# Reordering the sort prologue and table decode across engines: early one-hots and bias split, late overflow flag, ratios in two parts, second table copied by ScalarE, decode in two parts

A Trainium2 kernel in raw Bass, reviewed for correctness before it was run.

## The reference

~~~python
import numpy as np
import jax
import jax.numpy as jnp
def _softmax(x, axis=-1):
    return jax.nn.softmax(x, axis=axis)
def _gelu(x):
    return jax.nn.gelu(x, approximate=True)
def _silu(x):
    return jax.nn.silu(x)
def _sigmoid(x):
    return jax.nn.sigmoid(x)
def _layernorm(x, axis=-1, eps=1e-05):
    m = jnp.mean(x, axis=axis, keepdims=True)
    v = jnp.var(x, axis=axis, keepdims=True)
    return (x - m) / jnp.sqrt(v + eps)
def _scatter_add(tgt, idx, src, axis=0):
    return tgt.at[idx].add(src)
def _segment_sum(src, seg, n):
    return jax.ops.segment_sum(src, seg, n)
kernel_name = 'mk_gnn_resnorm_d1_gnn_r64_0eac73'
def setup_inputs(seed: int=0):
    np.random.seed(seed)
    _w = jnp.asarray
    def _rec_inputs():
        import jax
        import jax.numpy as jnp
        _gk = jax.random.key(seed)
        x = -0.000202 + 1 * jax.random.normal(jax.random.fold_in(_gk, 1), (100000, 128), jnp.float32)
        src = jax.random.randint(jax.random.fold_in(_gk, 2), (50000,), 0, 100000, jnp.int32)
        dst = jnp.minimum((100000 * jax.random.uniform(jax.random.fold_in(_gk, 3), (50000,)) ** 2.0).astype(jnp.int32), 99999)
        _o = jnp.argsort(dst, stable=True)
        src = src[_o]
        dst = dst[_o]
        return (x, src, dst)
    x, src, dst = _rec_inputs()
    def _L0_gnn_setup():
        import jax, jax.numpy as jnp
        import numpy as np
        N_NODES = 50000
        N_EDGES = 12500
        IN_CH = 128
        OUT_CH = 128
        key = jax.random.key(seed)
        k1, k2, k3, k4 = jax.random.split(key, 4)
        x = jax.random.normal(k1, (N_NODES, IN_CH), dtype=jnp.float32)
        edge_index = jax.random.randint(k2, (2, N_EDGES), 0, N_NODES, dtype=jnp.int64)
        W = jax.random.normal(k3, (OUT_CH, IN_CH), dtype=jnp.float32) / np.sqrt(IN_CH)
        b = jax.random.normal(k4, (OUT_CH,), dtype=jnp.float32) * 0.01
        agg_weight = jnp.ones((1,), dtype=jnp.float32)
        return {'x': x, 'edge_index': edge_index, 'W': W, 'b': b, 'agg_weight': agg_weight}
    _L0_gnn_all = _L0_gnn_setup()
    _L0_gnn_in = {k: v for k, v in _L0_gnn_all.items() if k in ('W', 'b', 'agg_weight')}
    del _L0_gnn_all
    return {'x': x, 'src': src, 'dst': dst, 'L0_gnn_W': _L0_gnn_in['W'], 'L0_gnn_b': _L0_gnn_in['b'], 'L0_gnn_agg_weight': _L0_gnn_in['agg_weight']}
def reference(x, src, dst, L0_gnn_W, L0_gnn_b, L0_gnn_agg_weight):
    import jax
    import jax.numpy as jnp
    def _L0_gnn_ref(x, edge_index, W, b, agg_weight):
        import jax, jax.numpy as jnp
        import numpy as np
        N_NODES = 50000
        N_EDGES = 12500
        IN_CH = 128
        OUT_CH = 128
        row, col = (edge_index[0], edge_index[1])
        messages = jnp.einsum('ei,oi->eo', x[col], W) + b
        out = jax.ops.segment_sum(messages * agg_weight, row, num_segments=x.shape[0])
        return out
    edge_index = jnp.stack([src, dst])
    x = _layernorm(x + _L0_gnn_ref(x, edge_index, L0_gnn_W, L0_gnn_b, L0_gnn_agg_weight), axis=-1)
    return x
_drawn_inputs = setup_inputs
def setup_inputs(seed=0):
    import zlib
    import numpy as np
    out = dict(_drawn_inputs(seed))
    spreads = {}
    factors = {'L0_gnn_b': 8.0}
    for name, (base, spread) in spreads.items():
        noise = np.random.default_rng([zlib.crc32(name.encode()), seed]).standard_normal(out[name].shape)
        drawn = base * np.exp(spread * noise) if base else spread * noise
        out[name] = jnp.asarray(drawn.astype(out[name].dtype))
    for name, factor in factors.items():
        out[name] = (out[name] * factor).astype(out[name].dtype)
    return out
~~~

## The kernel before

This version passed the check below.

Parts that the change does not touch are left out, as marked.

~~~python
import concourse.bass as bass
from concourse import mybir
from contextlib import ExitStack
def gnn_resnorm_kernel(nc, x, src, dst, W, b, agg_weight, hi_scratch, out, most=128):
    f32, i32 = mybir.dt.float32, mybir.dt.int32
    bf16, f16 = mybir.dt.bfloat16, mybir.dt.float16
    ALU, ACT, AX = mybir.AluOpType, mybir.ActivationFunctionType, mybir.AxisListType.X
    P = 128
    N, D = x.shape
    E = src.shape[0]
    GN = 4 * P
    G = N // GN
    PL = (N - G * GN) // 4
    GA = G + 1
    NP = GA // 2
    NB = 5 * NP
    TAIL = 64
    FIRST = [-(-2 * GN * k // 5) for k in range(6)]
    WIN = [(FIRST[k] - TAIL) % GN for k in range(5)]
    WIDTH = [FIRST[k + 1] - FIRST[k] + TAIL for k in range(5)]
    SW = max(WIDTH) + max(WIDTH) % 2
    TAIL_FROM = 2 * GN - 5 * TAIL
    LO = 16
    LO_BITS = 4
    HI = 64
    NS = HI * LO // 2
    C = -(-E // P)
    BC = 16
    B = -(-C // BC)
    CA = B * BC
    KB = 4
    PAD = 1 << 17
    FULL = 1 << 30
    RING = 8
    R = 4
    RX = 8
    EPS = 1e-5
    assert NS >= NB and 1 << LO_BITS == LO and CA <= KB * P and GA % R == 0 and GN == 512 and NB <= 512 and N <= 1 << 17
    ctx = ExitStack()
    with ctx:
        def sb(name, shape, dt=f32):
            return ctx.enter_context(nc.sbuf_tensor(name, shape, dt))
        def sem(name):
            return ctx.enter_context(nc.semaphore(name))
        def at_least(eng, s, count):
            if not isinstance(count, int) or count > 0:
                eng.wait_ge(s, count)
# ... lines 48 to 114 left out
        with ExitStack() as sorting:
            def sort_sb(name, shape, dt):
                return sorting.enter_context(nc.sbuf_tensor(name, shape, dt))
# ... lines 118 to 152 left out
        bank = [ctx.enter_context(nc.psum_tensor(f"bank{i}", [P, 512], f32)) for i in range(8)]
        TABLES = bank[0:2]
        PREFIX = bank[2:4]
        SORT = bank[4:6]
        SAME = bank[6:8]
        AGG, OUT, DEG = bank[0:2], bank[2:4] + bank[6:8], bank[4:6]
# ... lines 159 to 167 left out
        s_cols = sem("s_cols")
        s_cvt = sem("s_cvt")
        s_hilo = sem("s_hilo")
        s_scratch = sem("s_scratch")
        s_ohk = sem("s_ohk")
        s_hist = sem("s_hist")
        s_excess = sem("s_excess")
        s_excess_row = sem("s_excess_row")
        s_spill = sem("s_spill")
        s_spilled = sem("s_spilled")
        s_origin = sem("s_origin")
        s_zero = sem("s_zero")
        s_mx = sem("s_mx")
        s_mxT = sem("s_mxT")
        s_over = sem("s_over")
        s_hrow = [sem(f"s_hrow{i}") for i in range(2)]
        s_hiT = sem("s_hiT")
        s_prefix = sem("s_prefix")
        s_bnow = sem("s_bnow")
        s_same = sem("s_same")
        s_samec = sem("s_samec")
        s_q = sem("s_q")
        s_own = sem("s_own")
        s_place_at = sem("s_place_at")
        s_beyond = sem("s_beyond")
        s_slot = sem("s_slot")
        s_oh = sem("s_oh")
        s_oh2 = sem("s_oh2")
        s_place = sem("s_place")
        s_clean = sem("s_clean")
        s_dec = sem("s_dec")
        s_idx = sem("s_idx")
        s_g0 = [sem(f"s_g0_{i}") for i in range(RX // 2)]
        s_g12 = [sem(f"s_g12_{i}") for i in range(RX // 2)]
        s_g34 = [sem(f"s_g34_{i}") for i in range(RX // 2)]
        s_x = [sem(f"s_x{i}") for i in range(R)]
        s_st = [sem(f"s_st{i}") for i in range(R)]
        s_sel = sem("s_sel")
        s_agg = sem("s_agg")
        s_aggc = sem("s_aggc")
        s_out = sem("s_out")
        s_h = sem("s_h")
        s_stats = sem("s_stats")
# ... lines 211 to 257 left out
        SPAN = 4
# ... lines 259 to 261 left out
        def _(sp):
# ... lines 263 to 273 left out
            sp.dma_start(w_sb[:], W).then_inc(s_w, 16)
            sp.dma_start(b_bc[:], b.rearrange("(o d) -> o d", o=1).broadcast_to([P, D])).then_inc(s_w, 16)
            sp.dma_start(aw[:], agg_weight.rearrange("(o d) -> o d", o=1).broadcast_to([P, 1])).then_inc(s_w, 16)
            sp.wait_ge(s_rows, 1)
            sp.dma_start(hi_scratch.rearrange("(k r p) -> r k p", r=P, p=P), hi_rows[:]).then_inc(s_scratch, 16)
            sp.wait_ge(s_scratch, 16)
            def load_rows(k):
                at_least(sp, s_hiT, k - 1)
                sp.dma_start(hi_row[:, k % 2], hi_scratch[k * (BC * P):(k + 1) * (BC * P)].rearrange(
                    "(o n) -> o n", o=1).broadcast_to([P, BC * P])).then_inc(s_hrow[k % 2], 16)
            load_rows(0)
            load_rows(1)
            sp.wait_ge(s_excess, 1)
            sp.dma_start(excess_row[:].rearrange("o (h c) -> o h c", h=HI), excess[:]).then_inc(s_excess_row, 16)
            sp.wait_ge(s_spill, 2)
            sp.dma_start(spilled[:], spill_row[:, 0:NS].rearrange("o (h c) -> o h c", h=HI)).then_inc(s_spilled, 16)
            for k in range(2, B):
                load_rows(k)
            sp.wait_ge(s_over, 1)
            flag = sp.value_load(over[0:1, 0:1], min_val=0, max_val=1)
            with sp.If(flag):
# ... lines 295 to 307 left out
            with sp.Else():
                sp.wait_ge(s_place, C)
                def load(g, u, n, pair, m, mn):
                    at_least(sp, s_h, g - R + 1)
                    if isinstance(g, int) and g == G:
                        sp.dma_start(xt[0:PL, u], x[G * GN:N, :].rearrange("(p j) d -> p j d", j=4)).then_inc(s_x[u], 16)
                    else:
                        sp.dma_start(xt[:, u], x[bass.ds(g * GN, GN), :].rearrange("(p j) d -> p j d", j=4)
                                     ).then_inc(s_x[u], 16)
                def store(g, u, n, pair, m, mn):
                    sp.wait_ge(s_y, 4 * g + 4)
                    if isinstance(g, int) and g == G:
                        sp.dma_start(out[G * GN:N, :].rearrange("(p j) d -> p j d", j=4), y[0:PL, u]).then_inc(s_st[u], 16)
                    else:
                        sp.dma_start(out[bass.ds(g * GN, GN), :].rearrange("(p j) d -> p j d", j=4), y[:, u]
# ... lines 323 to 327 left out
        def _(pool):
# ... lines 329 to 350 left out
            nc.gpsimd.memset(before_now[:], 0.0).then_inc(s_const, 1)
            nc.gpsimd.memset(b3[:], 0.0).then_inc(s_const, 1)
            pool.wait_ge(s_const, 13)
            pool.wait_ge(s_cvt, 6)
            nc.gpsimd.tensor_copy(src_idx[:], src_col[:]).then_inc(z_init, 1)
            nc.gpsimd.tensor_copy(dst_idx[:], dst_col[:]).then_inc(z_init, 1)
            nc.gpsimd.memset(xg[:], 0.0).then_inc(s_clean, 1)
            pool.wait_ge(s_over, 1)
            flag = pool.value_load(over[0:1, 0:1], min_val=0, max_val=1)
            last_node = pool.to_reg(N - 1)
            with pool.If(flag):
                pool.wait_ge(s_place, C)
                nc.gpsimd.memset(xg1[:], 0.0).then_inc(z_init, 1)
                nc.gpsimd.memset(hg[:], 0.0).then_inc(z_init, 1)
# ... lines 365 to 382 left out
            with pool.Else():
                pool.wait_ge(s_clean, 1)
                def gather(g, u, n, pair, m, mn):
                    if u % 2 == 0:
                        pool.wait_ge(s_idx, pair + 1)
                        pool.nop(nofuse=True)
                    for k, landed in ((0, s_g0), (1, s_g12), (2, s_g12)) if u % 2 == 0 else ((3, s_g34), (4, s_g34)):
                        nc.gpsimd.indirect_dma_start(
                            out=xg[:, m, k], out_offset=None, in_=x,
                            in_offset=bass.IndirectOffsetOnAxis(ap=now[:, m, k, 0:1], axis=0)).then_inc(landed[m], 16)
                rounds(pool, [(gather, 0)])
        @block.tensor
        def _(pe):
            pe.wait_ge(s_const, 4)
            pe.wait_ge(s_w, 48)
            nc.tensor.transpose(bank[7][:, 0:P], w_sb[:], ident[:]).then_inc(s_cols, 1)
            def turn_rows(to, rows):
                for k in range(KB):
                    last = nc.tensor.transpose(to[:, k * P:(k + 1) * P], rows[:, k, :], ident[:])
                last.then_inc(s_cols, 1)
            pe.wait_ge(s_rows, 3)
            turn_rows(bank[1], turn[:, 1])
            turn_rows(bank[2], turn[:, 2])
            for k in range(B):
                pe.wait_ge(s_ohk, k + 1)
                for i in range(BC):
                    last = nc.tensor.matmul(SORT[0][0:HI, 0:LO], oh_hi[:, k, i], oh_lo[:, k, i],
                                            start=(k == 0 and i == 0), stop=(k == B - 1 and i == BC - 1),
                                            skip_group_check=True)
            last.then_inc(s_hist, 1)
            pe.wait_ge(s_rows, 7)
            turn_rows(bank[0], turn[:, 0])
            turn_rows(bank[3], word1[:].bitcast(f32))
            turn_rows(bank[2], word2[:].bitcast(f32))
            turn_rows(bank[6], turn[:, 3])
            turn_rows(bank[1], turn[:, 4])
            pe.wait_ge(s_mx, 1)
            nc.tensor.transpose(SORT[1][0:1, 0:HI], most_hi[:], ident[0:HI, 0:HI]).then_inc(s_mxT, 1)
            pe.wait_ge(s_zero, 1)
            pe.wait_ge(s_cvt, 6)
            def count(k, q, place_some):
                hot = lambda i: oh_hiT[:, q, i * P:(i + 1) * P]
                def prefix():
                    at_least(pe, s_bnow, k - 1)
                    for i in range(BC):
                        left = BC - i
                        nc.tensor.matmul(PREFIX[q][0:HI, (i + 1) * LO:(BC + 1) * LO].rearrange("h (c l) -> h c l", l=LO),
                                         oh_hi[:, k, i], oh_lo[:, k, i].unsqueeze(1).broadcast_to([P, left, LO]),
                                         start=(i == 0), stop=False, skip_group_check=True)
                    if k:
                        pe.wait_ge(s_bnow, k)
                        carried = before_now[:, 1 - q, BC * LO:(BC + 1) * LO]
                    else:
                        pe.wait_ge(s_origin, 2)
                        carried = origin[:]
                    nc.tensor.matmul(PREFIX[q][0:HI, 0:(BC + 1) * LO].rearrange("h (c l) -> h c l", l=LO),
                                     ident_bf[:, 0:HI], carried.unsqueeze(1).broadcast_to([P, BC + 1, LO]),
                                     start=False, stop=True, skip_group_check=True).then_inc(s_prefix, 1)
                def same(c):
                    at_least(pe, s_samec, k * 4 + (c - 1))
                    nc.tensor.matmul(SAME[c % 2][:], ident_bf[:], not_earlier[:].rearrange("p c e -> p (c e)"),
                                     start=True, stop=False, skip_group_check=True)
                    for j in range(4):
                        last = nc.tensor.matmul(SAME[c % 2][:, j * P:(j + 1) * P], hot(4 * c + j), hot(4 * c + j),
                                                start=False, stop=True, skip_group_check=True)
                    last.then_inc(s_same, 1)
                def add(c):
                    pe.wait_ge(s_samec, k * 4 + (c + 1))
                    for j in range(4):
                        i = 4 * c + j
                        ranks = SORT[q][:, i * LO:(i + 1) * LO]
                        nc.tensor.matmul(ranks, hot(i), before_now[:, q, i * LO:(i + 1) * LO], start=True, stop=False,
                                         skip_group_check=True)
                        last = nc.tensor.matmul(ranks, same_hi[:, c % 2, j], oh_lo[:, k, i], start=False, stop=True,
                                                skip_group_check=True)
                    return last
                prefix()
                pe.wait_ge(s_hiT, k + 1)
                same(0)
                same(1)
                place_some(0, 4)
                pe.wait_ge(s_bnow, k + 1)
                at_least(pe, s_own, k - 1)
                add(0)
                same(2)
                add(1)
                same(3)
                place_some(4, 8)
                add(2)
                add(3).then_inc(s_q, 1)
                place_some(8, BC)
            def place(k, q, lo, hi):
                for i in range(lo, hi):
                    pe.wait_ge(s_oh, k * (2 * BC) + (2 * i + 2))
                    pe.wait_ge(s_oh2, k * BC + (i + 1))
                    for w, hot in ((0, oh_s1[:, i % RING]), (1, oh_s2[:, i % RING])):
                        last = nc.tensor.matmul(TABLES[w][:, 0:NB], hot, oh_t[:, i % RING], start=(k == 0 and i == 0),
                                                stop=False, skip_group_check=True)
                    last.then_inc(s_place, 1)
            lagging(count, place)
            pe.wait_ge(s_over, 1)
            flag = pe.value_load(over[0:1, 0:1], min_val=0, max_val=1)
            with pe.If(flag):
                pe.wait_ge(s_dec, 2)
                with pe.Fori(0, C) as c:
                    pe.wait_ge(z_xg, 16 * c + 16)
                    nc.tensor.transpose(pT, xg1[:], ident[:]).then_inc(z_pT, 1)
                    pe.wait_ge(z_xgT, 2 * c + 2)
                    nc.tensor.matmul(pR, ones[:], diag[:], start=True, stop=True)
                    nc.tensor.matmul(pM, xgT[:], wT[:], start=True, stop=True).then_inc(z_msg_ps, 1)
                    pe.wait_ge(z_msg, c + 1)
                    pe.wait_ge(z_eq, c + 1)
                    nc.tensor.matmul(pC, eq[:], msg[:], start=True, stop=True).then_inc(z_comb, 1)
            with pe.Else():
                pe.wait_ge(s_dec, 2)
                def aggregate(g, u, n, pair, m, mn):
                    last_group = isinstance(g, int) and g == GA - 1
                    h, q = u // 2, u % 2
                    if q == 0:
                        parts = [(m, h, 0, TAIL, WIDTH[0]), (m, h, 1, 0, WIDTH[1]), (m, h, 2, 0, GN - WIN[2])]
                        pe.wait_ge(s_g0[m], 16 * mn + 16)
                        pe.wait_ge(s_g12[m], 32 * mn + 32)
                        pe.wait_ge(s_sel, 5 * pair + 3)
                    else:
                        parts = [(m, h, 2, GN - WIN[2], WIDTH[2]), (m, h, 3, 0, WIDTH[3]), (m, h, 4, 0, WIDTH[4])]
                        pe.wait_ge(s_g34[m], 32 * mn + 32)
                        if last_group:
                            pe.wait_ge(s_sel, 5 * pair + 5)
                        else:
                            m1 = (m + 1) % (RX // 2)
                            parts.append((m1, 1 - h, 0, 0, TAIL))
                            pe.wait_ge(s_g0[m1], 16 * mn + (32 if m1 == 0 else 16))
                            pe.wait_ge(s_sel, 5 * pair + 6)
                    at_least(pe, s_aggc, 2 * g - 2)
                    for of_deg in (False, True):
                        for i, (ring, half, k, lo, hi) in enumerate(parts):
                            at = (WIN[k] + lo) % GN
                            if of_deg:
                                last = nc.tensor.matmul(DEG[q][:, at:at + hi - lo], ones_deg[:], selh[:, half, k, lo:hi],
                                                        start=(i == 0), stop=(i == len(parts) - 1), skip_group_check=True)
                            else:
                                nc.tensor.matmul(AGG[q][:, at:at + hi - lo], xg[:, ring, k], sel[:, half, k, lo:hi],
                                                 start=(i == 0), stop=(i == len(parts) - 1), skip_group_check=True)
                    last.then_inc(s_agg, 1)
                def project(g, u, n, pair, m, mn):
                    pe.wait_ge(s_aggc, 2 * g + 2)
                    at_least(pe, s_h, g - 3)
# ... lines 530 to 539 left out
        def _(dve):
# ... lines 541 to 545 left out
            V = nc.vector
            LSR, LSL, AND, OR, XOR = (ALU.logical_shift_right, ALU.logical_shift_left, ALU.bitwise_and,
# ... lines 548 to 572 left out
            for k in range(B):
                cols = slice(k * BC, (k + 1) * BC)
                V.tensor_tensor(oh_lo[:, k], lo_col[:, cols].unsqueeze(2).broadcast_to([P, BC, LO]),
                                iota_hi[:, 0:LO].unsqueeze(1).broadcast_to([P, BC, LO]), ALU.is_equal)
                V.tensor_tensor(oh_hi[:, k], hi_col[:, cols].unsqueeze(2).broadcast_to([P, BC, HI]),
                                iota_hi[:].unsqueeze(1).broadcast_to([P, BC, HI]), ALU.is_equal).then_inc(s_ohk, 1)
            dve.wait_ge(s_dst, 48)
            V.tensor_scalar(e2[:], dst_rows[:], 4, 16, LSR, LSL)
            after(V.tensor_scalar(e0[:], pos[:], 16, None, LSL))
            V.tensor_scalar(word1[:], e2[:], FULL, None, OR)
            V.tensor_scalar(e1[:], dst_rows[:], 15, 25, AND, LSL)
            after(V.tensor_scalar(e0[:], e0[:], FULL, None, OR))
            V.tensor_tensor(word2[:], e0[:], e1[:], OR).then_inc(s_rows, 1)
            V.tensor_copy(turn[:, 3], src_rows[:]).then_inc(s_rows, 1)
            V.tensor_copy(turn[:, 4], dst_rows[:]).then_inc(s_rows, 1)
            V.tensor_copy(ident_bf[:], ident[:])
            V.tensor_scalar(not_earlier[:], later[:].unsqueeze(1).broadcast_to([P, 4, P]), -1.0, None, ALU.add
                            ).then_inc(s_zero, 1)
            V.memset(spill_row[:, 0:1], 0.0).then_inc(s_spill, 1)
            dve.wait_ge(s_cvt, 6)
            after(V.reciprocal(ratio_col[:], w1_col[:]))
            V.tensor_tensor(ratio_col[:], w2_col[:], ratio_col[:], ALU.mult).then_inc(s_zero, 1)
            dve.wait_ge(s_hist, 1)
            after(V.tensor_copy(counts[:], SORT[0][0:HI, 0:LO]))
            heads, tails = (counts[:].rearrange("h (c two) -> h c two", two=2)[:, :, i] for i in range(2))
            V.scalar_tensor_tensor(excess[:], heads, -float(P), tails, ALU.add, ALU.add).then_inc(s_excess, 1)
            dve.wait_ge(s_excess_row, 16)
            V.tensor_tensor_scan(spill_row[:, 1:NS + 1], excess_row[:], zero_row[:], 0.0, ALU.add, ALU.max
                                 ).then_inc(s_spill, 1)
            dve.wait_ge(s_spilled, 16)
            origins = origin[0:HI].rearrange("h (c two) -> h c two", two=2)
            V.tensor_copy(origins[:, :, 0], spilled[:]).then_inc(s_origin, 1)
            V.tensor_tensor(origins[:, :, 1], spilled[:], heads, ALU.add).then_inc(s_origin, 1)
            after(V.tensor_tensor(head_end[:], spilled[:], heads, ALU.add))
            V.tensor_reduce(most_hi[:], head_end[:], AX, ALU.max).then_inc(s_mx, 1)
            def rank(k, q, hots_some):
                dve.wait_ge(s_hrow[q], 16 * (k // 2) + 16)
                at_least(dve, s_q, k - 1)
                V.tensor_scalar(oh_hiT[:, q], hi_row[:, q], part[:], None, ALU.is_equal).then_inc(s_hiT, 1)
                hots_some(0, BC)
                dve.wait_ge(s_q, k + 1)
                V.tensor_tensor(own[:], SORT[q][:, 0:BC * LO].rearrange("p (c l) -> p c l", l=LO),
                                oh_lo[:, k], ALU.mult).then_inc(s_own, 1)
                dve.wait_ge(s_own, k + 1)
                V.tensor_reduce(place_at[:], own[:], AX, ALU.add).then_inc(s_place_at, 1)
                dve.wait_ge(s_place_at, k + 1)
                V.tensor_scalar(beyond[:], place_at[:], float(P), None, ALU.is_ge).then_inc(s_beyond, 1)
                dve.wait_ge(s_beyond, k + 1)
                V.scalar_tensor_tensor(slot[:, q], beyond[:], -float(P), place_at[:], ALU.mult, ALU.add).then_inc(s_slot, 1)
                V.tensor_tensor(t_now[:, q], beyond[:], t_col[:, k * BC:(k + 1) * BC], ALU.add).then_inc(s_slot, 1)
            def spread(k, q, lo, hi):
                dve.wait_ge(s_slot, 2 * k + 2)
                for i in range(lo, hi):
                    at_least(dve, s_place, k * BC + (i - RING + 1))
                    V.tensor_scalar(oh_s1[:, i % RING], iota_nb[:, 0:P], slot[:, q, i:i + 1],
                                    w1_col[:, k * BC + i:k * BC + i + 1], ALU.is_equal, ALU.mult).then_inc(s_oh, 1)
                    V.tensor_scalar(oh_t[:, i % RING], iota_nb[:], t_now[:, q, i:i + 1], None, ALU.is_equal).then_inc(s_oh, 1)
            dve.wait_ge(s_mxT, 1)
            after(V.tensor_reduce(most_all[:], SORT[1][0:1, 0:HI], AX, ALU.max))
            V.tensor_scalar(over[:], most_all[:], float(most), None, ALU.is_gt).then_inc(s_over, 1)
            lagging(rank, spread)
            after(V.tensor_copy(b_parts[:, 0], b_bc[0:3]))
            after(V.tensor_tensor(b_res[:], b_bc[0:3], b_parts[:, 0], ALU.subtract))
            after(V.tensor_copy(b_parts[:, 1], b_res[:]))
            after(V.tensor_tensor(b_acc[:], b_res[:], b_parts[:, 1], ALU.subtract))
            after(V.tensor_copy(b_parts[:, 2], b_acc[:]))
            after(V.tensor_scalar(b_acc[:], b_parts[:, 0], ident[0:3, 0:1], None, ALU.mult))
            after(V.scalar_tensor_tensor(b_res[:], b_parts[:, 1], ident[0:3, 1:2], b_acc[:], ALU.mult, ALU.add))
            after(V.scalar_tensor_tensor(b3[0:3], b_parts[:, 2], ident[0:3, 2:3], b_res[:], ALU.mult, ALU.add))
            dve.wait_ge(s_place, C)
            V.tensor_copy(tab1, TABLES[0][:, 0:NB]).then_inc(s_dec, 1)
            V.tensor_copy(tab2, TABLES[1][:, 0:NB]).then_inc(s_dec, 1)
            dve.wait_ge(s_dec, 2)
            i1, i2 = tab1.bitcast(i32), tab2.bitcast(i32)
            V.tensor_scalar(emp, i1, FULL, FULL, XOR, AND)
            V.tensor_scalar(low4, i2, 15 << 25, 25, AND, LSR)
            after(V.tensor_scalar(tabi[:], i1, 8191 << 16, 12, AND, LSR))
            after(V.tensor_tensor(low4, low4, tabi[:], OR))
            after(V.tensor_scalar(tabi[:], emp, 30, None, LSR))
            after(V.scalar_tensor_tensor(table[:, :, 0], tabi[:], part[:], low4, ALU.mult, ALU.add))
            after(V.tensor_scalar(emp, emp, 20, None, LSR))
            after(V.tensor_scalar(tabq[:], i2, (GN - 1) << 16, 16, AND, LSR))
            after(V.tensor_tensor(table[:, :, 1], tabq[:], emp, OR))
            flag = dve.value_load(over[0:1, 0:1], min_val=0, max_val=1)
            with dve.If(flag):
                dve.wait_ge(z_init, 4)
                after(V.tensor_scalar(baw[:], b_bc[:], aw[:], None, ALU.mult))
                with dve.Fori(0, C) as c:
                    mine = src_col[:, bass.ds(c, 1)]
                    V.tensor_copy(now_dst[:], dst_idx[:, bass.ds(c, 1)]).then_inc(z_now, 1)
                    V.tensor_copy(now_src[:], src_idx[:, bass.ds(c, 1)]).then_inc(z_now, 1)
                    dve.wait_ge(z_pT, c + 1)
                    V.tensor_copy(xgT[:], pT).then_inc(z_xgT, 1)
                    V.tensor_scalar(diag[:], ident[:], mine, None, ALU.mult).then_inc(z_xgT, 1)
                    dve.wait_ge(z_msg_ps, c + 1)
                    V.scalar_tensor_tensor(msg[:], pM, aw[:], baw[:], ALU.mult, ALU.add).then_inc(z_msg, 1)
                    V.tensor_scalar(eq[:], pR, mine, None, ALU.is_equal).then_inc(z_eq, 1)
                    dve.wait_ge(z_eq, c + 1)
                    V.scalar_tensor_tensor(junk[:], eq[:], 1.0, earlier[:], ALU.mult, ALU.mult,
                                           accum_out=cnt[:]).then_inc(z_cnt, 1)
                    dve.wait_ge(z_cnt, 3 * c + 1)
                    V.tensor_scalar(skip[:], cnt[:], 1.0, float(1 << 20), ALU.min, ALU.mult).then_inc(z_cnt, 1)
                    dve.wait_ge(z_cnt, 3 * c + 2)
                    V.tensor_tensor(widx[:], skip[:], mine, ALU.add).then_inc(z_cnt, 1)
                    dve.wait_ge(z_comb, c + 1)
                    dve.wait_ge(z_hg, 16 * c + 16)
                    dve.wait_ge(z_cnt, 3 * c + 3)
                    V.tensor_tensor(msg[:], pC, hg[:], ALU.add).then_inc(z_hnew, 1)
                def layernorm(p, g):
                    dve.wait_ge(z_h, 16 * g + 16)
                    hh, qq = h[0:p, 0], xt[0:p, 0]
                    V.tensor_reduce(st[0:p, 0, :], hh, AX, ALU.add).then_inc(z_var, 1)
                    dve.wait_ge(z_var, 5 * g + 1)
                    V.tensor_scalar(st[0:p, 1, :], st[0:p, 0, :], 1.0 / D, None, ALU.mult).then_inc(z_var, 1)
                    dve.wait_ge(z_var, 5 * g + 2)
                    V.tensor_tensor(hh, hh, st[0:p, 1, :].unsqueeze(2).broadcast_to([p, 4, D]), ALU.subtract
                                    ).then_inc(z_var, 1)
                    dve.wait_ge(z_var, 5 * g + 3)
                    V.tensor_tensor(qq, hh, hh, ALU.mult).then_inc(z_sq, 1)
                    dve.wait_ge(z_sq, g + 1)
                    V.tensor_reduce(st[0:p, 2, :], qq, AX, ALU.add).then_inc(z_var, 1)
                    dve.wait_ge(z_var, 5 * g + 4)
                    V.tensor_scalar(st[0:p, 0, :], st[0:p, 2, :], 1.0 / D, EPS, ALU.mult, ALU.add).then_inc(z_var, 1)
                    dve.wait_ge(z_std, 2 * g + 1)
                    V.reciprocal(st[0:p, 2, :], st[0:p, 3, :]).then_inc(z_std, 1)
                    dve.wait_ge(z_std, 2 * g + 2)
                    V.tensor_tensor(hh, hh, st[0:p, 2, :].unsqueeze(2).broadcast_to([p, 4, D]), ALU.mult
                                    ).then_inc(z_norm, 1)
                with dve.Fori(0, G) as g:
                    layernorm(P, g)
                layernorm(PL, G)
            with dve.Else():
                def fetch(g, u, n, pair, m, mn):
                    if u % 2 == 0:
                        at_least(dve, s_agg, g - (RX - 2))
                        V.tensor_copy(now[:, m].rearrange("p k w -> p (k w)"),
                                      table[:, bass.ds(pair * 5, 5)].rearrange("p k w -> p (k w)")).then_inc(s_idx, 1)
                def select(g, u, n, pair, m, mn):
                    if u % 2 == 0:
                        dve.wait_ge(s_idx, pair + 1)
                        at_least(dve, s_agg, g - (R - 2))
                    for k in (0, 1, 2) if u % 2 == 0 else (3, 4):
                        V.tensor_scalar(sel[:, u // 2, k, 0:WIDTH[k]], iota_win[:, WIN[k]:WIN[k] + WIDTH[k]],
                                        now[:, m, k, 1:2], None, ALU.is_equal).then_inc(s_sel, 1)
                def add_x(g, u, n, pair, m, mn):
                    dve.wait_ge(s_out, g + 1)
                    dve.wait_ge(s_x[u], 16 * n + 16)
                    at_least(dve, s_y, 4 * g - 4 * R + 4)
                    V.scalar_tensor_tensor(h[:, u].rearrange("p j d -> p (j d)"), OUT[u][:], aw[:],
                                           xt[:, u].rearrange("p j d -> p (j d)"), ALU.mult, ALU.add).then_inc(s_h, 1)
                def moments(g, u, n, pair, m, mn):
                    dve.wait_ge(s_h, g + 1)
                    for j in range(4):
                        V.bn_stats(stats[:, u, j], h[:, u, j]).then_inc(s_stats, 1)
                def combine(g, u, n, pair, m, mn):
                    dve.wait_ge(s_stats, 4 * g + 4)
                    dve.nop(nofuse=True)
                    for j in range(4):
                        V.bn_aggr(mv[:, u, j], stats[:, u, j]).then_inc(s_mv, 1)
                def invert(g, u, n, pair, m, mn):
                    dve.wait_ge(s_std, g + 1)
                    V.reciprocal(rstd[:, u], std[:, u]).then_inc(s_rstd, 1)
                def recentre(g, u, n, pair, m, mn):
                    dve.wait_ge(s_rstd, 2 * g + 1)
                    V.scalar_tensor_tensor(shift[:, u], mv[:, u, :, 0], -1.0, rstd[:, u], ALU.mult, ALU.mult
# ... lines 738 to 741 left out
        def _(act):
            act.wait_ge(s_cols, 1)
            nc.scalar.copy(wT[:], bank[7][:, 0:P]).then_inc(s_cvt, 1)
            for turned_back, (column, turned) in enumerate(((t_col, bank[0]), (w1_col, bank[3]), (w2_col, bank[2]),
                                                            (src_col, bank[6]), (dst_col, bank[1]))):
                act.wait_ge(s_cols, 4 + turned_back)
                nc.scalar.copy(column[:], turned[:]).then_inc(s_cvt, 1)
            def clip(k, q, scale_some):
                act.wait_ge(s_prefix, k + 1)
                at_least(act, s_q, k - 1)
                nc.scalar.copy(before_now[0:HI, q], PREFIX[q][0:HI, 0:(BC + 1) * LO]).then_inc(s_bnow, 1)
                def same(c):
                    act.wait_ge(s_same, k * 4 + (c + 1))
                    nc.scalar.activation(same_hi[:, c % 2].rearrange("p j e -> p (j e)"), SAME[c % 2][:], ACT.Relu
                                         ).then_inc(s_samec, 1)
                scale_some(0, 4)
                same(0)
                same(1)
                scale_some(4, 8)
                same(2)
                same(3)
                scale_some(8, BC)
            def second_word(k, q, lo, hi):
                for i in range(lo, hi):
                    act.wait_ge(s_oh, k * (2 * BC) + (2 * i + 1))
                    at_least(act, s_place, k * BC + (i - RING + 1))
                    nc.scalar.activation(oh_s2[:, i % RING], oh_s1[:, i % RING], ACT.Copy, scale=ratio_col[:, k * BC + i:k * BC + i + 1]
                                         ).then_inc(s_oh2, 1)
            act.wait_ge(s_zero, 2)
            lagging(clip, second_word)
            act.wait_ge(s_over, 1)
            flag = act.value_load(over[0:1, 0:1], min_val=0, max_val=1)
            with act.If(flag):
                def root(p, g):
                    act.wait_ge(z_var, 5 * g + 5)
                    nc.scalar.activation(st[0:p, 3, :], st[0:p, 0, :], ACT.Sqrt).then_inc(z_std, 1)
                with act.Fori(0, G) as g:
                    root(P, g)
                root(PL, G)
            with act.Else():
                def keep_sums(g, u, n, pair, m, mn):
                    act.wait_ge(s_agg, g + 1)
                    at_least(act, s_out, g - 1)
                    nc.scalar.copy(aggT[:, u % 2], AGG[u % 2][:]).then_inc(s_aggc, 1)
                    nc.scalar.copy(deg[:, u % 2], DEG[u % 2][:]).then_inc(s_aggc, 1)
                def spread_of(g, u, n, pair, m, mn):
                    act.wait_ge(s_mv, 4 * g + 4)
                    nc.scalar.activation(std[:, u], mv[:, u, :, 1], ACT.Sqrt, bias=eps[:]).then_inc(s_std, 1)
                def normalise(g, u, n, pair, m, mn):
                    act.wait_ge(s_rstd, 2 * g + 2)
                    at_least(act, s_st[u], 16 * n)
                    for j in range(4):
                        nc.scalar.activation(y[:, u, j], h[:, u, j], ACT.Identity, bias=shift[:, u, j:j + 1],
                                             scale=rstd[:, u, j:j + 1]).then_inc(s_y, 1)
                rounds(act, [(keep_sums, 0), (spread_of, 2), (normalise, 3)])
_INS = ['x', 'src', 'dst', 'L0_gnn_W', 'L0_gnn_b', 'L0_gnn_agg_weight']
def kernel(**inputs):
# ... lines 799 to 804 left out
    for name in _INS:
        a = _np.ascontiguousarray(inputs[name])
        arrays[f"in_{name}"] = a
        args.append(nc.dram_tensor(f"in_{name}", a.shape, _mybir.dt.from_np(a.dtype), kind="ExternalInput").ap())
    slots = 4 * 128 * 128
    args.append(nc.dram_tensor("hi_scratch", (slots,), _mybir.dt.bfloat16, kind="Internal").ap())
    args.append(nc.dram_tensor("out_0", inputs['x'].shape, _mybir.dt.float32, kind="ExternalOutput").ap())
# ... lines 812 to 815 left out
~~~

## The change

The change shortens the serial start of the kernel and the hand-over from edge sorting to aggregation. The first two transposed one-hots, the first two SAME products and the bias split are moved into time that VectorE and TensorE spent waiting. The overflow flag and most of the weight ratios move into batch 1. At the hand-over ScalarE copies the second table while VectorE copies the first, and only the first 20 table columns are decoded before the first four index sets are published.

~~~diff
--- before.py
+++ after.py
@@ -179,8 +179,11 @@
         s_zero = sem("s_zero")
         s_mx = sem("s_mx")
         s_mxT = sem("s_mxT")
         s_over = sem("s_over")
+        s_ratio = sem("s_ratio")
+        s_dec1 = sem("s_dec1")
+        s_dec2 = sem("s_dec2")
         s_hrow = [sem(f"s_hrow{i}") for i in range(2)]
         s_hiT = sem("s_hiT")
         s_prefix = sem("s_prefix")
         s_bnow = sem("s_bnow")
@@ -194,9 +197,8 @@
         s_oh = sem("s_oh")
         s_oh2 = sem("s_oh2")
         s_place = sem("s_place")
         s_clean = sem("s_clean")
-        s_dec = sem("s_dec")
         s_idx = sem("s_idx")
         s_g0 = [sem(f"s_g0_{i}") for i in range(RX // 2)]
         s_g12 = [sem(f"s_g12_{i}") for i in range(RX // 2)]
         s_g34 = [sem(f"s_g34_{i}") for i in range(RX // 2)]
@@ -415,10 +417,8 @@
             turn_rows(bank[3], word1[:].bitcast(f32))
             turn_rows(bank[2], word2[:].bitcast(f32))
             turn_rows(bank[6], turn[:, 3])
             turn_rows(bank[1], turn[:, 4])
-            pe.wait_ge(s_mx, 1)
-            nc.tensor.transpose(SORT[1][0:1, 0:HI], most_hi[:], ident[0:HI, 0:HI]).then_inc(s_mxT, 1)
             pe.wait_ge(s_zero, 1)
             pe.wait_ge(s_cvt, 6)
             def count(k, q, place_some):
                 hot = lambda i: oh_hiT[:, q, i * P:(i + 1) * P]
@@ -455,15 +455,22 @@
                                          skip_group_check=True)
                         last = nc.tensor.matmul(ranks, same_hi[:, c % 2, j], oh_lo[:, k, i], start=False, stop=True,
                                                 skip_group_check=True)
                     return last
-                prefix()
+                if k:
+                    prefix()
                 pe.wait_ge(s_hiT, k + 1)
                 same(0)
                 same(1)
+                if k == 0:
+                    prefix()
+                    pe.wait_ge(s_mx, 1)
+                    nc.tensor.transpose(SORT[1][0:1, 0:HI], most_hi[:], ident[0:HI, 0:HI]).then_inc(s_mxT, 1)
                 place_some(0, 4)
                 pe.wait_ge(s_bnow, k + 1)
                 at_least(pe, s_own, k - 1)
+                if k == 1:
+                    pe.wait_ge(s_over, 1)
                 add(0)
                 same(2)
                 add(1)
                 same(3)
@@ -482,9 +489,10 @@
             lagging(count, place)
             pe.wait_ge(s_over, 1)
             flag = pe.value_load(over[0:1, 0:1], min_val=0, max_val=1)
             with pe.If(flag):
-                pe.wait_ge(s_dec, 2)
+                pe.wait_ge(s_dec1, 1)
+                pe.wait_ge(s_dec2, 1)
                 with pe.Fori(0, C) as c:
                     pe.wait_ge(z_xg, 16 * c + 16)
                     nc.tensor.transpose(pT, xg1[:], ident[:]).then_inc(z_pT, 1)
                     pe.wait_ge(z_xgT, 2 * c + 2)
@@ -493,9 +501,10 @@
                     pe.wait_ge(z_msg, c + 1)
                     pe.wait_ge(z_eq, c + 1)
                     nc.tensor.matmul(pC, eq[:], msg[:], start=True, stop=True).then_inc(z_comb, 1)
             with pe.Else():
-                pe.wait_ge(s_dec, 2)
+                pe.wait_ge(s_dec1, 1)
+                pe.wait_ge(s_dec2, 1)
                 def aggregate(g, u, n, pair, m, mn):
                     last_group = isinstance(g, int) and g == GA - 1
                     h, q = u // 2, u % 2
                     if q == 0:
@@ -588,29 +597,51 @@
             V.tensor_copy(ident_bf[:], ident[:])
             V.tensor_scalar(not_earlier[:], later[:].unsqueeze(1).broadcast_to([P, 4, P]), -1.0, None, ALU.add
                             ).then_inc(s_zero, 1)
             V.memset(spill_row[:, 0:1], 0.0).then_inc(s_spill, 1)
-            dve.wait_ge(s_cvt, 6)
-            after(V.reciprocal(ratio_col[:], w1_col[:]))
-            V.tensor_tensor(ratio_col[:], w2_col[:], ratio_col[:], ALU.mult).then_inc(s_zero, 1)
+            def first_hots(k):
+                dve.wait_ge(s_hrow[k], 16)
+                V.tensor_scalar(oh_hiT[:, k], hi_row[:, k], part[:], None, ALU.is_equal).then_inc(s_hiT, 1)
+            first_hots(0)
+            first_hots(1)
             dve.wait_ge(s_hist, 1)
             after(V.tensor_copy(counts[:], SORT[0][0:HI, 0:LO]))
             heads, tails = (counts[:].rearrange("h (c two) -> h c two", two=2)[:, :, i] for i in range(2))
             V.scalar_tensor_tensor(excess[:], heads, -float(P), tails, ALU.add, ALU.add).then_inc(s_excess, 1)
+            after(V.tensor_copy(b_parts[:, 0], b_bc[0:3]))
+            after(V.tensor_tensor(b_res[:], b_bc[0:3], b_parts[:, 0], ALU.subtract))
+            after(V.tensor_copy(b_parts[:, 1], b_res[:]))
+            after(V.tensor_tensor(b_acc[:], b_res[:], b_parts[:, 1], ALU.subtract))
+            after(V.tensor_copy(b_parts[:, 2], b_acc[:]))
+            after(V.tensor_scalar(b_acc[:], b_parts[:, 0], ident[0:3, 0:1], None, ALU.mult))
+            after(V.scalar_tensor_tensor(b_res[:], b_parts[:, 1], ident[0:3, 1:2], b_acc[:], ALU.mult, ALU.add))
+            after(V.scalar_tensor_tensor(b3[0:3], b_parts[:, 2], ident[0:3, 2:3], b_res[:], ALU.mult, ALU.add))
             dve.wait_ge(s_excess_row, 16)
             V.tensor_tensor_scan(spill_row[:, 1:NS + 1], excess_row[:], zero_row[:], 0.0, ALU.add, ALU.max
                                  ).then_inc(s_spill, 1)
+            dve.wait_ge(s_cvt, 6)
+            early = 4 * BC
+            after(V.reciprocal(ratio_col[:, 0:early], w1_col[:, 0:early]))
+            V.tensor_tensor(ratio_col[:, 0:early], w2_col[:, 0:early], ratio_col[:, 0:early], ALU.mult).then_inc(s_ratio, 1)
             dve.wait_ge(s_spilled, 16)
             origins = origin[0:HI].rearrange("h (c two) -> h c two", two=2)
             V.tensor_copy(origins[:, :, 0], spilled[:]).then_inc(s_origin, 1)
             V.tensor_tensor(origins[:, :, 1], spilled[:], heads, ALU.add).then_inc(s_origin, 1)
             after(V.tensor_tensor(head_end[:], spilled[:], heads, ALU.add))
             V.tensor_reduce(most_hi[:], head_end[:], AX, ALU.max).then_inc(s_mx, 1)
             def rank(k, q, hots_some):
-                dve.wait_ge(s_hrow[q], 16 * (k // 2) + 16)
-                at_least(dve, s_q, k - 1)
-                V.tensor_scalar(oh_hiT[:, q], hi_row[:, q], part[:], None, ALU.is_equal).then_inc(s_hiT, 1)
+                if k > 1:
+                    dve.wait_ge(s_hrow[q], 16 * (k // 2) + 16)
+                    dve.wait_ge(s_q, k - 1)
+                    V.tensor_scalar(oh_hiT[:, q], hi_row[:, q], part[:], None, ALU.is_equal).then_inc(s_hiT, 1)
                 hots_some(0, BC)
+                if k == 1:
+                    after(V.reciprocal(ratio_col[:, early:], w1_col[:, early:]))
+                    V.tensor_tensor(ratio_col[:, early:], w2_col[:, early:], ratio_col[:, early:], ALU.mult
+                                    ).then_inc(s_ratio, 1)
+                    dve.wait_ge(s_mxT, 1)
+                    after(V.tensor_reduce(most_all[:], SORT[1][0:1, 0:HI], AX, ALU.max))
+                    V.tensor_scalar(over[:], most_all[:], float(most), None, ALU.is_gt).then_inc(s_over, 1)
                 dve.wait_ge(s_q, k + 1)
                 V.tensor_tensor(own[:], SORT[q][:, 0:BC * LO].rearrange("p (c l) -> p c l", l=LO),
                                 oh_lo[:, k], ALU.mult).then_inc(s_own, 1)
                 dve.wait_ge(s_own, k + 1)
@@ -626,35 +657,29 @@
                     at_least(dve, s_place, k * BC + (i - RING + 1))
                     V.tensor_scalar(oh_s1[:, i % RING], iota_nb[:, 0:P], slot[:, q, i:i + 1],
                                     w1_col[:, k * BC + i:k * BC + i + 1], ALU.is_equal, ALU.mult).then_inc(s_oh, 1)
                     V.tensor_scalar(oh_t[:, i % RING], iota_nb[:], t_now[:, q, i:i + 1], None, ALU.is_equal).then_inc(s_oh, 1)
-            dve.wait_ge(s_mxT, 1)
-            after(V.tensor_reduce(most_all[:], SORT[1][0:1, 0:HI], AX, ALU.max))
-            V.tensor_scalar(over[:], most_all[:], float(most), None, ALU.is_gt).then_inc(s_over, 1)
             lagging(rank, spread)
-            after(V.tensor_copy(b_parts[:, 0], b_bc[0:3]))
-            after(V.tensor_tensor(b_res[:], b_bc[0:3], b_parts[:, 0], ALU.subtract))
-            after(V.tensor_copy(b_parts[:, 1], b_res[:]))
-            after(V.tensor_tensor(b_acc[:], b_res[:], b_parts[:, 1], ALU.subtract))
-            after(V.tensor_copy(b_parts[:, 2], b_acc[:]))
-            after(V.tensor_scalar(b_acc[:], b_parts[:, 0], ident[0:3, 0:1], None, ALU.mult))
-            after(V.scalar_tensor_tensor(b_res[:], b_parts[:, 1], ident[0:3, 1:2], b_acc[:], ALU.mult, ALU.add))
-            after(V.scalar_tensor_tensor(b3[0:3], b_parts[:, 2], ident[0:3, 2:3], b_res[:], ALU.mult, ALU.add))
+            dve.wait_ge(s_over, 1)
+            flag = dve.value_load(over[0:1, 0:1], min_val=0, max_val=1)
             dve.wait_ge(s_place, C)
-            V.tensor_copy(tab1, TABLES[0][:, 0:NB]).then_inc(s_dec, 1)
-            V.tensor_copy(tab2, TABLES[1][:, 0:NB]).then_inc(s_dec, 1)
-            dve.wait_ge(s_dec, 2)
+            V.tensor_copy(tab1, TABLES[0][:, 0:NB]).then_inc(s_dec1, 1)
+            dve.wait_ge(s_dec1, 1)
+            dve.wait_ge(s_dec2, 1)
             i1, i2 = tab1.bitcast(i32), tab2.bitcast(i32)
-            V.tensor_scalar(emp, i1, FULL, FULL, XOR, AND)
-            V.tensor_scalar(low4, i2, 15 << 25, 25, AND, LSR)
-            after(V.tensor_scalar(tabi[:], i1, 8191 << 16, 12, AND, LSR))
-            after(V.tensor_tensor(low4, low4, tabi[:], OR))
-            after(V.tensor_scalar(tabi[:], emp, 30, None, LSR))
-            after(V.scalar_tensor_tensor(table[:, :, 0], tabi[:], part[:], low4, ALU.mult, ALU.add))
-            after(V.tensor_scalar(emp, emp, 20, None, LSR))
-            after(V.tensor_scalar(tabq[:], i2, (GN - 1) << 16, 16, AND, LSR))
-            after(V.tensor_tensor(table[:, :, 1], tabq[:], emp, OR))
-            flag = dve.value_load(over[0:1, 0:1], min_val=0, max_val=1)
+            def decode(lo, hi):
+                c = slice(lo, hi)
+                V.tensor_scalar(emp[:, c], i1[:, c], FULL, FULL, XOR, AND)
+                V.tensor_scalar(low4[:, c], i2[:, c], 15 << 25, 25, AND, LSR)
+                after(V.tensor_scalar(tabi[:, c], i1[:, c], 8191 << 16, 12, AND, LSR))
+                after(V.tensor_tensor(low4[:, c], low4[:, c], tabi[:, c], OR))
+                after(V.tensor_scalar(tabi[:, c], emp[:, c], 30, None, LSR))
+                after(V.scalar_tensor_tensor(table[:, c, 0], tabi[:, c], part[:], low4[:, c], ALU.mult, ALU.add))
+                after(V.tensor_scalar(emp[:, c], emp[:, c], 20, None, LSR))
+                after(V.tensor_scalar(tabq[:, c], i2[:, c], (GN - 1) << 16, 16, AND, LSR))
+                after(V.tensor_tensor(table[:, c, 1], tabq[:, c], emp[:, c], OR))
+            head = 5 * (RX // 2)
+            decode(0, head)
             with dve.If(flag):
                 dve.wait_ge(z_init, 4)
                 after(V.tensor_scalar(baw[:], b_bc[:], aw[:], None, ALU.mult))
                 with dve.Fori(0, C) as c:
@@ -701,10 +726,14 @@
                 with dve.Fori(0, G) as g:
                     layernorm(P, g)
                 layernorm(PL, G)
             with dve.Else():
+                for pair in range(RX // 2):
+                    V.tensor_copy(now[:, pair].rearrange("p k w -> p (k w)"),
+                                  table[:, pair * 5:pair * 5 + 5].rearrange("p k w -> p (k w)")).then_inc(s_idx, 1)
+                decode(head, NB)
                 def fetch(g, u, n, pair, m, mn):
-                    if u % 2 == 0:
+                    if u % 2 == 0 and not (isinstance(g, int) and g < RX):
                         at_least(dve, s_agg, g - (RX - 2))
                         V.tensor_copy(now[:, m].rearrange("p k w -> p (k w)"),
                                       table[:, bass.ds(pair * 5, 5)].rearrange("p k w -> p (k w)")).then_inc(s_idx, 1)
                 def select(g, u, n, pair, m, mn):
@@ -761,15 +790,17 @@
                 same(2)
                 same(3)
                 scale_some(8, BC)
             def second_word(k, q, lo, hi):
+                act.wait_ge(s_ratio, 1 if k < 4 else 2)
                 for i in range(lo, hi):
                     act.wait_ge(s_oh, k * (2 * BC) + (2 * i + 1))
                     at_least(act, s_place, k * BC + (i - RING + 1))
                     nc.scalar.activation(oh_s2[:, i % RING], oh_s1[:, i % RING], ACT.Copy, scale=ratio_col[:, k * BC + i:k * BC + i + 1]
                                          ).then_inc(s_oh2, 1)
-            act.wait_ge(s_zero, 2)
             lagging(clip, second_word)
+            act.wait_ge(s_place, C)
+            nc.scalar.copy(tab2, TABLES[1][:, 0:NB]).then_inc(s_dec2, 1)
             act.wait_ge(s_over, 1)
             flag = act.value_load(over[0:1, 0:1], min_val=0, max_val=1)
             with act.If(flag):
                 def root(p, g):
~~~

## The check

The check is the build for the chip, then a run in the instruction-level simulator with its race detector on. The run must end, and the outputs must be finite and agree with the reference within bounds. The ways it can end:

A. it passes
B. a data race: two accesses to the same memory (SBUF, PSUM or DRAM) that nothing orders, a PSUM bank conflict among them
C. a semaphore race: a wait that different increments can meet, or an increment or clear that is not ordered with a wait and can change what the wait sees
D. deadlock or hang: instructions wait on each other for ever, whether the build finds the cycle, the simulator stops, or the run times out
E. NaN or inf turns up in an output or on the way
F. wrong values: finite, but they differ from the reference by more than the check allows
G. a read of memory that was never written or still holds another tile's data, or an access out of bounds
H. the build refuses the kernel: no space, an operand or instruction that the hardware rules do not allow, or a check of the builder such as low-precision accumulation
I. the chip stops the program with an error

## The review, before the run

**Least trusted place: the overflow flag inside batch 1.** `s_over` used to be raised before `lagging(rank, spread)`, and PE waited for it only after all batches. Now PE needs it in the middle of `count(1)`, and VectorE raises it in the middle of `rank(1)`.

`lagging` is not shown. Its name, the `place_some`/`hots_some` callbacks and the two-deep `slot[:, q]` point to the second function running one batch behind. On that reading, batch 1 carries the spreading and placing of batch 0.

PE in `count(1)`:
- `prefix()`, `same(0)` and `same(1)` run first.
- `place_some(0, 4)` then places items 0 to 3 of batch 0. Each ends in `last.then_inc(s_place, 1)`, so `s_place` is 4.
- `if k == 1: pe.wait_ge(s_over, 1)` comes next. Items 4 to 7 are placed only later, by `place_some(4, 8)` after `add(1)` and `same(3)`.

VectorE in `rank(1)`:
- `hots_some(0, BC)` runs all 16 items of `spread(0, ...)` before the new `if k == 1:` block.
- Each item first does `at_least(dve, s_place, k * BC + (i - RING + 1))` with `RING = 8`, so item i needs `s_place >= i - 7`.
- Items 8 to 11 need 1 to 4 and pass. Item 12 needs 5.
- `s_over` is incremented only after item 15, which needs 8.

PE holds `s_place` at 4 until `s_over` is 1, and VectorE holds `s_over` at 0 until `s_place` reaches 5 and then 8. No other engine increments either one. ScalarE's `second_word` only supplies `s_oh2` and stalls behind VectorE. The cycle does not depend on data or timing. Placing four more items before the PE wait, or raising `s_over` before `hots_some`, would break it.

**Second doubtful place: `after` inside branches.** Its body is hidden. If it counts in Python, as the other waits here do, tracing `after(V.tensor_scalar(baw[:], ...))` in the `If` advances the count. `decode(head, NB)` in the `Else` would then wait for one increment more than that path makes. The old `Else` never called `after`. This would also hang, but later.

**Checked in the prologue**
- `first_hots` waits for `s_hrow[0]` and `s_hrow[1]`. SP issues both loads before its `s_excess` wait, so there is no cycle. `rank` repeats the hot only for `k > 1`, so `s_hiT` still reaches k + 1.
- `same(0)` and `same(1)` before `prefix()` write banks 6 and 7 after `pe.wait_ge(s_cvt, 6)`, so ScalarE's earlier reads are over.
- `prefix(0)` waits for `s_origin`. In the code shown, the VectorE chain to it needs only `s_hist`, the SP transfers and `s_cvt`, none of which needs `count(0)`.
- The transpose into `SORT[1]` follows `s_mx`. VectorE's read follows `s_mxT`, and overwriting by `add(0)` of batch 1 is guarded by `s_over`. The memory order is right; the position of the wait is what closes the cycle.
- `b_bc` is loaded before the moved bias code, because `s_hist` comes from PE after `pe.wait_ge(s_w, 48)`. Any overlay of `b_parts` rests on hidden lines.
- `ratio_col` has 64 early columns, which cover batches 0 to 3. `act.wait_ge(s_ratio, 1 if k < 4 else 2)` matches.

**Checked at the hand-over**
- `tab2` on ScalarE follows `s_place >= C`. VectorE waits for both `s_dec1` and `s_dec2`, and so does PE before it reuses banks 0 and 1.
- The first four `now` copies use table columns 0 to 19, exactly `head = 20`. They raise `s_idx` to 4, and `fetch` skips static `g < 8`, provided the peeled rounds are Python integers.
- Gathers can now overlap `decode(head, NB)`. This is safe if the decode scratch does not lie in `xg`. The early unordered `memset(xg)` already ruled that out in the passing version.

Numerics are unchanged: the same operations run on slices.

A 0.07, B 0.05, C 0.02, D 0.79, E 0.01, F 0.02, G 0.01, H 0.02, I 0.01

Forecast: D

## The result

The version deadlocked.

~~~text
DeadlockException: Deadlock detected!
simulate(): machine quiescent with 19 timeline(s) still parked — deadlock:
  core 0 I-1556: parked on SemWait { wait: SyncWait { sync_type: semaphore, id: 122, ant_name: Some("s_over"), wait_mode: sem_ge_imm, wait_value: Some(1), wait_reg: None }, receive_overhead_ns: 12 }
  core 0 I-588: parked on SemWait { wait: SyncWait { sync_type: semaphore, id: 122, ant_name: Some("s_over"), wait_mode: sem_ge_imm, wait_value: Some(1), wait_reg: None }, receive_overhead_ns: 8 }
  core 0 I-6235: parked on SemWait { wait: SyncWait { sync_type: semaphore, id: 140, ant_name: Some("s_place"), wait_mode: sem_ge_imm, wait_value: Some(5), wait_reg: None }, receive_overhead_ns: 7 }
  core 0 I-6236: parked on DeviceAcquire { device: Engine { engine: DVE, component: WAIT_STAGE }, role: OTHER, parts: DeviceParts { mask: 65535, mode: 0 } }
  core 0 I-6238: parked on DeviceAcquire { device: Engine { engine: DVE, component: WAIT_STAGE }, role: OTHER, parts: DeviceParts { mask: 65535, mode: 0 } }
  core 0 I-6239: parked on DeviceAcquire { device: Engine { engine: DVE, component: WAIT_STAGE }, role: OTHER, parts: DeviceParts { mask: 65535, mode: 0 } }
  core 0 I-6241: parked on DeviceAcquire { device: Engine { engine: DVE, component: WAIT_STAGE }, role: OTHER, parts: DeviceParts { mask: 65535, mode: 0 } }
  core 0 I-6242: parked on DeviceAcquire { device: Engine { engine: DVE, component: WAIT_STAGE }, role: OTHER, parts: DeviceParts { mask: 65535, mode: 0 } }
  core 0 I-6244: parked on DeviceAcquire { device: Engine { engine: DVE, component: WAIT_STAGE }, role: OTHER, parts: DeviceParts { mask: 65535, mode: 0 } }
  core 0 I-6245: parked on DeviceAcquire { device: Engine { engine: DVE, component: WAIT_STAGE }, role: OTHER, parts: DeviceParts { mask: 65535, mode: 0 } }
  core 0 I-6246: parked on DeviceAcquire { device: Engine { engine: DVE, component: WAIT_STAGE }, role: OTHER, parts: DeviceParts { mask: 65535, mode: 0 } }
  core 0 I-6254: parked on DeviceAcquire { device: Engine { engine: DVE, component: ISSUE_QUEUE }, role: OTHER, parts: DeviceParts { mask: 65535, mode: 0 } }
  core 0 I-76: parked on SemWait { wait: SyncWait { sync_type: semaphore, id: 128, ant_name: Some("s_hiT"), wait_mode: sem_ge_imm, wait_value: Some(3), wait_reg: None }, receive_overhead_ns: 0 }
  core 0 I-9042: parked on SemWait { wait: SyncWait { sync_type: semaphore, id: 131, ant_name: Some("s_same"), wait_mode: sem_ge_imm, wait_value: Some(7), wait_reg: None }, receive_overhead_ns: 8 }
  core 0 I-904
~~~

## The repair

A later version passed the same check. Against the failing version:

~~~diff
--- before.py
+++ after.py
@@ -210,18 +210,19 @@
         s_out = sem("s_out")
         s_h = sem("s_h")
         s_stats = sem("s_stats")
         s_mv = sem("s_mv")
         s_std = sem("s_std")
         s_rstd = sem("s_rstd")
         s_y = sem("s_y")
         z_seed = sem("z_seed")
         z_init = sem("z_init")
+        z_baw = sem("z_baw")
         z_xg = sem("z_xg")
         z_hg = sem("z_hg")
         z_pT = sem("z_pT")
         z_xgT = sem("z_xgT")
         z_msg_ps = sem("z_msg_ps")
         z_eq = sem("z_eq")
         z_msg = sem("z_msg")
         z_comb = sem("z_comb")
         z_hnew = sem("z_hnew")
@@ -627,26 +628,27 @@
             V.tensor_copy(origins[:, :, 0], spilled[:]).then_inc(s_origin, 1)
             V.tensor_tensor(origins[:, :, 1], spilled[:], heads, ALU.add).then_inc(s_origin, 1)
             after(V.tensor_tensor(head_end[:], spilled[:], heads, ALU.add))
             V.tensor_reduce(most_hi[:], head_end[:], AX, ALU.max).then_inc(s_mx, 1)
             def rank(k, q, hots_some):
                 if k > 1:
                     dve.wait_ge(s_hrow[q], 16 * (k // 2) + 16)
                     dve.wait_ge(s_q, k - 1)
                     V.tensor_scalar(oh_hiT[:, q], hi_row[:, q], part[:], None, ALU.is_equal).then_inc(s_hiT, 1)
+                if k == 1:
+                    dve.wait_ge(s_mxT, 1)
+                    after(V.tensor_reduce(most_all[:], SORT[1][0:1, 0:HI], AX, ALU.max))
+                    V.tensor_scalar(over[:], most_all[:], float(most), None, ALU.is_gt).then_inc(s_over, 1)
                 hots_some(0, BC)
                 if k == 1:
                     after(V.reciprocal(ratio_col[:, early:], w1_col[:, early:]))
                     V.tensor_tensor(ratio_col[:, early:], w2_col[:, early:], ratio_col[:, early:], ALU.mult
                                     ).then_inc(s_ratio, 1)
-                    dve.wait_ge(s_mxT, 1)
-                    after(V.tensor_reduce(most_all[:], SORT[1][0:1, 0:HI], AX, ALU.max))
-                    V.tensor_scalar(over[:], most_all[:], float(most), None, ALU.is_gt).then_inc(s_over, 1)
                 dve.wait_ge(s_q, k + 1)
                 V.tensor_tensor(own[:], SORT[q][:, 0:BC * LO].rearrange("p (c l) -> p c l", l=LO),
                                 oh_lo[:, k], ALU.mult).then_inc(s_own, 1)
                 dve.wait_ge(s_own, k + 1)
                 V.tensor_reduce(place_at[:], own[:], AX, ALU.add).then_inc(s_place_at, 1)
                 dve.wait_ge(s_place_at, k + 1)
                 V.tensor_scalar(beyond[:], place_at[:], float(P), None, ALU.is_ge).then_inc(s_beyond, 1)
                 dve.wait_ge(s_beyond, k + 1)
                 V.scalar_tensor_tensor(slot[:, q], beyond[:], -float(P), place_at[:], ALU.mult, ALU.add).then_inc(s_slot, 1)
@@ -675,19 +677,20 @@
                 after(V.tensor_scalar(tabi[:, c], emp[:, c], 30, None, LSR))
                 after(V.scalar_tensor_tensor(table[:, c, 0], tabi[:, c], part[:], low4[:, c], ALU.mult, ALU.add))
                 after(V.tensor_scalar(emp[:, c], emp[:, c], 20, None, LSR))
                 after(V.tensor_scalar(tabq[:, c], i2[:, c], (GN - 1) << 16, 16, AND, LSR))
                 after(V.tensor_tensor(table[:, c, 1], tabq[:, c], emp[:, c], OR))
             head = 5 * (RX // 2)
             decode(0, head)
             with dve.If(flag):
                 dve.wait_ge(z_init, 4)
-                after(V.tensor_scalar(baw[:], b_bc[:], aw[:], None, ALU.mult))
+                V.tensor_scalar(baw[:], b_bc[:], aw[:], None, ALU.mult).then_inc(z_baw, 1)
+                dve.wait_ge(z_baw, 1)
                 with dve.Fori(0, C) as c:
                     mine = src_col[:, bass.ds(c, 1)]
                     V.tensor_copy(now_dst[:], dst_idx[:, bass.ds(c, 1)]).then_inc(z_now, 1)
                     V.tensor_copy(now_src[:], src_idx[:, bass.ds(c, 1)]).then_inc(z_now, 1)
                     dve.wait_ge(z_pT, c + 1)
                     V.tensor_copy(xgT[:], pT).then_inc(z_xgT, 1)
                     V.tensor_scalar(diag[:], ident[:], mine, None, ALU.mult).then_inc(z_xgT, 1)
                     dve.wait_ge(z_msg_ps, c + 1)
                     V.scalar_tensor_tensor(msg[:], pM, aw[:], baw[:], ALU.mult, ALU.add).then_inc(z_msg, 1)
~~~

## Which parts matter

Each of these was run through the same check:

- only the part of the repair at lines 219 to 219 (from `z_xg = sem("z_xg")`) of the failing version: deadlocked, as before
- only the part of the repair at lines 636 to 636 (from `hots_some(0, BC)`) of the failing version: failed with a data race ("PsumBankConflict: PSUM bank conflict (core 0): DVE READ(bank5) and the earlier PE WRITE(bank5) both use PSUM bank 5, partitions 0-31, and nothing orders them: the earlier instruction is PE instruction #584 and engine DVE is only synchronized with PE instructions through #568. Two engines may not access one 2048-byte PSUM bank within the same 32-partition quadrant at the same time, reads included and whether or not their bytes overlap (here partitions 0-127 on PE and 0-0 on DVE): the bank is one single-ported RAM per partition and the hardware does not ar")
- only the part of the repair at lines 641 to 643 (from `dve.wait_ge(s_mxT, 1)`) of the failing version: deadlocked, as before
- the repair without its part at lines 636 to 636 (from `hots_some(0, BC)`) of the failing version: deadlocked, as before
- the repair without its part at lines 641 to 643 (from `dve.wait_ge(s_mxT, 1)`) of the failing version: failed with a data race ("PsumBankConflict: PSUM bank conflict (core 0): DVE READ(bank5) and the earlier PE WRITE(bank5) both use PSUM bank 5, partitions 0-31, and nothing orders them: the earlier instruction is PE instruction #584 and engine DVE is only synchronized with PE instructions through #568. Two engines may not access one 2048-byte PSUM bank within the same 32-partition quadrant at the same time, reads included and whether or not their bytes overlap (here partitions 0-127 on PE and 0-0 on DVE): the bank is one single-ported RAM per partition and the hardware does not ar")
- the repair without its part at lines 684 to 684 (from `after(V.tensor_scalar(baw[:], b_bc[:], aw[:], None, ALU.mult))`) of the failing version: deadlocked, as before

## Why

**The first fault: where `s_over` is raised in batch 1.**

On TensorE, `count(1)` runs in this order:
- `place_some(0, 4)` places items 0 to 3 of batch 0, which brings `s_place` to 4.
- `if k == 1: pe.wait_ge(s_over, 1)`.
- `add(0)`, `same(2)`, `add(1)`, `same(3)`, and then `place_some(4, 8)`, which makes the fifth `s_place` increment.

On VectorE, `rank(1)` runs in this order:
- `hots_some(0, BC)`, all 16 items of `spread` for batch 0. Item i waits for `s_place` at `k * BC + (i - RING + 1)`, which is i - 7.
- The `if k == 1:` block, which ends in `.then_inc(s_over, 1)`.

VectorE waits for a fifth placement that TensorE holds behind its wait for `s_over`. TensorE waits for an `s_over` that VectorE holds behind its wait for the fifth placement.

The tool message agrees:
- I-6235 waits for `s_place` 5. With `BC = 16` and `RING = 8`, only k = 0, i = 12 gives 5. The DVE instructions printed after it are parked on DVE's wait stage or, in one case, its issue queue.
- In the printed part of the message, two instructions wait for `s_over` 1. In the code shown, TensorE in `count(1)` and GpSimd before its branch are the ones that can be there.
- `s_same` 7 is 1 * 4 + (2 + 1), ScalarE's `same(2)` in `clip(1)`. TensorE issues that product after its `s_over` wait.
- `s_hiT` 3 is SP's `load_rows(4)`. Only `rank(2)` would raise it.

**The repair of the first fault** moves the three flag lines ahead of `hots_some`. Their input, `s_mxT`, comes from TensorE in `count(0)`, so nothing in the cycle is needed to raise `s_over`. The read of `SORT[1]` still comes before batch 1's `add(0)` overwrites it. This is a cure: TensorE's wait stays, and it can now be met.

The runs of parts support this:
- The insertion alone, or the repair without the deletion, leaves a second read of `SORT[1]` after `hots_some`. TensorE has been released by then, and the run ends in a bank 5 conflict between a DVE read and a PE write.
- The deletion alone, or the repair without the insertion, leaves nothing that raises `s_over`. Both deadlocked.

**The second fault: `after` in the `If`.** The repair without its part at line 684 has the flag moved and the duplicate removed, yet it deadlocked. So the line `after(V.tensor_scalar(baw[:], b_bc[:], aw[:], None, ALU.mult))` is a separate cause, and the first deadlock hid it.

The body of `after` is not shown. The likely mechanism is a count kept in Python over one semaphore:
- Tracing the `If` raises the count by one.
- `decode(head, NB)` in the `Else` then waits for one increment more than that path makes.
- The version before had the same line, but no `after` followed it in the part of the `Else` that is shown. The change added some.

The repair gives `baw` its own semaphore, `z_baw`, with an explicit wait, so on that reading tracing the `If` no longer adds to the shared count. The declaration at line 219 only serves this; alone it changed nothing.

**Not changed by the repair:** the early one-hots, the moved bias split, the `s_ratio` halves, ScalarE's copy of `tab2` and the split decode are the same in the later version that passed. Of these, the split decode takes part in the second fault, because its second half calls `after` in the `Else`.

**Not settled:** the messages of the deadlocked part runs are not printed, so it is not shown where the second deadlock parks. That the `Else` path was taken is inferred from the second fault hanging at all.

## On a chip

Yes, it would hang on a chip: the first cycle depends only on the fixed order of waits and increments in two engines' programs, and the skill's page "Debugging Trainium Hangs" lists an unsatisfiable set of semaphore waits as a cause of hangs. The second fault would hang the same way on the `Else` path if `after` counts as inferred. No chip run is shown.

## The review in hindsight

The forecast was right and named the cycle that the tool reported. The deciding step was to put numbers on both sides of one batch: "Item 12 needs 5" against "PE holds `s_place` at 4 until `s_over` is 1". The message's wait value of 5 is that number.

The second doubtful place was right as well. The review said that `after` in the `If` would make `decode(head, NB)` wait for "one increment more than that path makes" and "would also hang, but later". The repair without line 684 still deadlocked. The review rightly kept this conditional, since the body of `after` is left out.

One small statement was wrong: ScalarE "stalls behind VectorE". The message shows a wait for `s_same` 7, which is ScalarE waiting for TensorE's `same(2)` in batch 1. VectorE had already made the hots for items up to 11, so `scale_some(4, 8)` could finish. Walking through `clip(1)` would have shown this. It does not affect the cycle.

Of its two proposed ways out, raising `s_over` before `hots_some` is the one the repair uses. Placing four more items before the TensorE wait also fits the arithmetic, but was not run.

## What to carry to other kernels

When a wait or its increment moves into a pipelined loop, list what each engine must finish before it in that same trip, and compare ring depths with the partial counts reached there: here a ring of 8 against 4 placements. A guard can be needed for memory order and still be met too late, so check whether the guarded read can move earlier together with its increment while the guard stays; leaving a second copy of the guarded read behind brought a PSUM bank conflict. When a helper that may count waits while the code is traced is used in both arms of a runtime branch, check the count on each path separately. After one deadlock is explained, keep looking, because a second can lie behind it.
